# A change to a kernel

A Trainium2 kernel in raw Bass. Each change is traced through the code before it is run; then its result is given, and at the end why.

## The inputs

From the reference program:

~~~python
kernel_name = 'mk_gnn_preln_d4_gnn_r32_c6fd5d'
~~~

The reference program's inputs, by name, type and shape:

~~~text
x: float32 [3125, 64]
src: int32 [103125]
dst: int32 [103125]
edge_attr_64: float32 [103125, 64]
edge_attr_64_n2: float32 [103125, 64]
edge_type_8: int32 [103125]
edge_weight: float32 [103125]
L0_gnn_W_self: float32 [2, 64, 64]
L0_gnn_W_neigh: float32 [2, 64, 64]
L0_gnn_b_neigh: float32 [2, 64]
L1_gnn_a_mu0: float32 [64]
L1_gnn_a_ls0: float32 [64]
L1_gnn_a_mu1: float32 [64]
L1_gnn_a_ls1: float32 [64]
L1_gnn_W0: float32 [64, 64]
L1_gnn_b0: float32 [64]
L1_gnn_W1: float32 [64, 64]
L1_gnn_b1: float32 [64]
L2_gnn_W1l: float32 [64, 320]
L2_gnn_b1l: float32 [320]
L2_gnn_W1r: float32 [64, 320]
L2_gnn_b1r: float32 [320]
L2_gnn_att1: float32 [5, 64]
L2_gnn_bias1: float32 [64]
L2_gnn_W2l: float32 [64, 320]
L2_gnn_b2l: float32 [320]
L2_gnn_W2r: float32 [64, 320]
L2_gnn_b2r: float32 [320]
L2_gnn_att2: float32 [5, 64]
L2_gnn_bias2: float32 [64]
L2_gnn_Wfc: float32 [64, 64]
L2_gnn_bfc: float32 [64]
L3_gnn_W1: float32 [8, 64, 64]
L3_gnn_Q1: float32 [8, 64, 4]
L3_gnn_K1: float32 [8, 64, 4]
L3_gnn_b1: float32 [64]
L3_gnn_W2: float32 [8, 64, 64]
L3_gnn_Q2: float32 [8, 64, 4]
L3_gnn_K2: float32 [8, 64, 4]
L3_gnn_b2: float32 [64]
~~~

## The kernel

This version passes the check below. Parts that the changes do not touch are left out, as marked.

~~~python
import concourse.bass as bass
from concourse import mybir
from concourse.alu_op_type import AluOpType as ALU
from contextlib import ExitStack
F32 = mybir.dt.float32
BF16 = mybir.dt.bfloat16
I32 = mybir.dt.int32
ACT = mybir.ActivationFunctionType
AX = mybir.AxisListType.X
P = 128
N = 3125
E = 103125
D = 64
BN = 125
NB = N // BN
# ... lines 16 to 18 left out
NS = NT * P
EP = 125
HALF = 8
K = 4
U = K * HALF
TURNS = NCH // U
GROUPS = NCH // HALF
PAIR = 2 * HALF
NG = NS // HALF
PER = 7
FETCH = 2
FIVE = 5
BANK = 512
# ... lines 32 to 37 stand in the diff
TINY = 1e-16
SLOPE = 0.2
FAR = -1e30
SRC, SRC_TYPE, DLOC, WEIGHT, SRC_LO, SRC_HI, TYPE, SRC_FIFTH = range(8)
assert NCH * C >= E + NB * C and NCH % U == 0 and NS >= NCH
def build(nc, io, out):
    ctx = ExitStack()
    with ctx:
        phase = [0]
        def sb(name, shape, dt=F32, stack=ctx, side=None):
            return stack.enter_context(nc.sbuf_tensor(f"{name}_{phase[0]}", shape, dt, side=side))
        def pb(name, shape, dt=F32, stack=ctx):
            return stack.enter_context(nc.psum_tensor(f"{name}_{phase[0]}", shape, dt))
        def sem(name):
            return ctx.enter_context(nc.semaphore(name))
        meta = io["edge_fields"]
        chunk_row_dram = nc.dram_tensor("chunk_rows", [3, NS], I32, kind="Internal").ap()
# ... lines 55 to 61 stand in the diff
        stash_a = nc.dram_tensor("stash_a", [NG, P, HALF * (HA * D + HA)], F32, kind="Internal").ap()
        stash_r = nc.dram_tensor("stash_r", [NG, P, HALF * (D + HR)], F32, kind="Internal").ap()
        X = sb("X", [BN, NB, D])
        H = sb("H", [BN, NB, D])
        ident = sb("ident", [P, P])
        ident_b = sb("ident_b", [P, P], BF16)
# ... lines 68 to 72 left out
        att_bc = sb("att_bc", [P, 2, HA * D])
        w2 = sb("w2", [D + 1, 4, HA * D])
# ... lines 75 to 79 left out
        src_all = sb("src_all", [P, NS], I32)
# ... lines 81 to 93 left out
        def link(ins):
            steps[0] += 1
            ins.then_inc(dve_step, 1)
            nc.vector.wait_ge(dve_step, steps[0])
# ... lines 98 to 122 left out
        NW = 5
# ... lines 124 to 130 left out
        def norm(act, dve, part_of, st_tiles, scale=None):
# ... lines 132 to 146 left out
            if scale is not None:
                link(v.tensor_tensor(var[:, :], var[:, :], scale, ALU.mult))
            for g in range(NB // NW):
                some = slice(NW * g, NW * (g + 1))
                v.scalar_tensor_tensor(H[:, some, :], cen[:, some, :], 0.0, var[:, some].unsqueeze(2).to_broadcast([BN, NW, D]),
                                       ALU.max, ALU.mult).then_inc(rows_ready.sem, 1)
        def write_rows(sp):
            for g in range(NB // NW):
                sp.wait_ge(rows_ready.sem, rows_ready.at(g + 1))
                for some in PARTS:
                    sp.dma_start(node_table.rearrange("(p b) f -> p (b f)", p=BN)[some, NW * g * D:NW * (g + 1) * D],
                                 H[some, NW * g:NW * (g + 1), :].rearrange("p b f -> p (b f)")).then_inc(nodes_written.sem, 16)
            sp.wait_ge(nodes_written.sem, nodes_written.at(32 * (NB // NW)))
        st = ExitStack()
        with st:
# ... lines 162 to 179 left out
            be = sb("be", [P, 3, NT], F32, st)
# ... lines 181 to 186 left out
            base = sb("base", [P, NT], F32, st)
# ... lines 188 to 204 left out
            with nc.Block() as block:
                @block.sync
                def _(sp):
                    for some in PARTS:
                        sp.dma_start(dst_l[some, :], io["dst"].rearrange("(p k) -> p k", p=EP)[some, :]).then_inc(s_dst, 16)
                    for some in PARTS:
                        sp.dma_start(X[some, :, :], io["x"].rearrange("(b p) f -> p b f", p=BN)[some, :, :]).then_inc(s_rows, 16)
# ... lines 212 to 249 left out
                def _(pool):
# ... lines 251 to 258 left out
                    for t in range(NT):
                        pool.indirect_dma_start(got[:, t, :, :].rearrange("p c a -> p (c a)"), None, meta,
                                                bass.IndirectOffsetOnAxis(e0i[:, t:t + 1], 0)).then_inc(s_got, 16)
# ... lines 262 to 278 left out
                def _(act):
                    act.wait_ge(s_rowsT, 1)
                    nc.scalar.activation(rows7[:, :, :], ps_row[0:NT, 0:3 * P].rearrange("t (k c) -> t k c", k=3),
                                         ACT.Copy).then_inc(s_rowsC, 1)
                    norm(act, None, "scalar", norm_tiles)
                    for a, slot in enumerate(ORDER):
# ... lines 285 to 287 left out
                        nc.scalar.activation(dest, ps_turn[:, a % 2, 0:NS], ACT.Copy).then_inc(s_slotC, 1)
# ... lines 289 to 293 left out
                def _(dve):
# ... lines 295 to 327 left out
                    link(v.scalar_tensor_tensor(e0c[:, :], cid[:, :], float(C), padc[:, :], ALU.mult, ALU.subtract))
                    link(v.tensor_tensor(nv[:, :], endc[:, :], e0c[:, :], ALU.subtract))
                    v.tensor_scalar(e0i[:, :], e0c[:, :], float(E), None, ALU.min).then_inc(s_idx, 1)
                    link(v.tensor_scalar(be[:, 1, :], e0c[:, :], float(E - 1), None, ALU.min))
                    link(v.tensor_scalar(be[:, 2, :], be[:, 0, :], float(D + 1), None, ALU.mult))
                    for b in range(PER, NB, PER):
                        link(v.tensor_scalar(later[:, :], be[:, 0, :], float(b), float(BANK - PER * (D + 1)), ALU.is_ge, ALU.mult))
# ... lines 335 to 337 left out
                    v.tensor_scalar(base[:, :], be[:, 0, :], float(BN), -1.0, ALU.mult, ALU.add).then_inc(s_idx, 1)
# ... lines 339 to 354 left out
                    link(v.tensor_scalar(lo_i[:, :, :], a_src, -float(BN // 2), 1.0 / BN, ALU.add, ALU.mult))
                    link(v.tensor_copy(high, lo_i[:, :, :]))
                    link(v.scalar_tensor_tensor(low, high, -float(BN), a_src, ALU.mult, ALU.add))
                    for beyond, edge, by in ((ALU.is_lt, 0.0, -1.0), (ALU.is_ge, float(BN), 1.0)):
                        link(v.tensor_scalar(over[:, :, :], low, edge, by, beyond, ALU.mult))
                        link(v.tensor_tensor(high, high, over[:, :, :], ALU.add))
                        link(v.scalar_tensor_tensor(low, over[:, :, :], -float(BN), low, ALU.mult, ALU.add))
                    table_row = fin[:, SRC, :, :]
                    link(v.scalar_tensor_tensor(table_row, low, float(NB), high, ALU.mult, ALU.add))
                    dve.sem_inc(s_slotA, 1)
                    v.scalar_tensor_tensor(fin[:, SRC_TYPE, :, :], table_row, float(R), fields[:, 2, :, :], ALU.mult, ALU.add).then_inc(s_slotA, 1)
# ... lines 366 to 368 left out
                    link(v.tensor_scalar(fifth, high, float(FIVE), None, ALU.is_ge))
                    for b in range(2, FIVE):
                        link(v.scalar_tensor_tensor(fifth, high, float(FIVE * b), fifth, ALU.is_ge, ALU.add))
                    dve.sem_inc(s_slotA, 1)
                    v.scalar_tensor_tensor(over[:, :, :], fifth, -float(FIVE * BN), a_src, ALU.mult, ALU.add).then_inc(s_over, 1)
# ... lines 374 to 413 left out
        index_kept = Counted("index_kept")
# ... lines 415 to 429 left out
        chunk_done = Counted("chunks_done", U)
# ... lines 431 to 442 left out
        def blocks_of(chunk, n, row=None, most=NB - 1):
            return nc.values_load_multi_w_load_instructions(
                (rows[0:1, 0, :] if row is None else row)[:, bass.ds(chunk, n)], engines=[mybir.EngineType.PE], min_val=0, max_val=most,
                skip_runtime_bounds_check_because="blocks are counted below NB")[1]
        def group_of(k):
            return slice(HALF * k, HALF * (k + 1))
        def chunks_free(engine, i, k):
            engine.wait_ge(chunk_done.sem, chunk_done.at((i - 1) * U + HALF * (k + 1)))
        def rows_free(pool, i, k):
            chunks_free(pool, i, k)
            pool.sem_inc(pool_seen, 1)
            pool.wait_ge(stashed[k].sem, stashed[k].at(16 * i))
        def keep_index(act, IDX, index, i, k):
            nc.scalar.activation(IDX[:, k, :], index[:, bass.ds(i * U + HALF * k, HALF)], ACT.Copy).then_inc(index_kept.sem, 1)
        def gather_loop(pool, G, width, table, IDX, free, count=HALF):
            with pool.Fori(0, TURNS) as i:
                for k in range(K):
                    free(pool, i, k)
                    pool.sem_inc(pool_seen, 1)
                    pool.wait_ge(index_kept.sem, index_kept.at(K * i + k + 1))
                    pool.sem_inc(pool_seen, 1)
                    for q in range(count):
                        pool.indirect_dma_start(G[:, HALF * k + q, 0:width], None, table,
                                                bass.IndirectOffsetOnAxis(IDX[:, k, q:q + 1], 0)
                                                ).then_inc(gathered[k].sem, 16)
        def make_onehots(S, i, k, pos):
            return nc.vector.tensor_tensor(
                S[:, group_of(k), :], pos[:, 0:BN].unsqueeze(1).to_broadcast([P, HALF, BN]),
                dloc[:, bass.ds(i * U + HALF * k, HALF)].unsqueeze(2).to_broadcast([P, HALF, BN]), ALU.is_equal)
        def load_onehots(sp, S, i, k):
            sp.dma_start(S[:, group_of(k), :].rearrange("p c d -> p (c d)"),
                         onehots_dram[bass.ds(K * i + k, 1), :, :].rearrange("o p r -> (o p) r")).then_inc(onehots_in[k].sem, 16)
        def zero_sums(ps, zero, banks):
            for k in range(banks):
                nc.tensor.matmul(ps[:, k * BANK:(k + 1) * BANK], zero[:, 0:P], zero[:, :], start=True, stop=True)
        def sum_chunk(ps_sum, S, j, M, width, at):
            return nc.tensor.matmul(ps_sum[0:BN, bass.ds(at, width)], S[:, j, :], M,
# ... lines 480 to 491 left out
        def dense(cat, k, pieces, take, before=None, after=None, sp_program=None, between=None, act_between=None, also=None, slices=None):
            phase[0] += 1
            es = ExitStack()
            with es:
# ... lines 496 to 498 left out
                with nc.Block() as block:
# ... lines 500 to 545 left out
                    def _(act):
                        for b in range(NB):
# ... lines 548 to 550 left out
                            nc.scalar.activation(catT[0:k, b % 2, 0:BN], ps_t[0:k, b % 2, 0:BN], ACT.Copy).then_inc(copied_b.sem, 1)
# ... lines 552 to 582 left out
        def make_ids(ids):
            for a in range(FIVE):
                last = nc.vector.tensor_scalar(ids[:, a:a + 1], part[:, 0:1], float(BN * a), None, ALU.add)
            link(last)
        def load_low_row(sp, LR, i, k, fetch=FETCH):
# ... lines 588 to 611 left out
        def pick_rows(dve, HI, BR, ps_G, G, i, k, fetch=FETCH, rows_of=None):
# ... lines 613 to 636 left out
        def weighted_sums(CAT, inv_deg, has, hist):
            phase[0] += 1
            es = ExitStack()
            with es:
                IDX = sb("index", [P, K, HALF], I32, es)
                W = sb("weights", [P, K, HALF], F32, es)
                G = sb("gathered_rows", [P, U, D], F32, es)
# ... lines 644 to 666 left out
                with nc.Block() as block:
# ... lines 668 to 682 left out
                    def _(act):
# ... lines 684 to 686 left out
                        with act.Fori(0, TURNS) as i:
                            for k in range(K):
# ... lines 689 to 693 left out
                                else:
                                    act.wait_ge(onehots_in[k].sem, onehots_in[k].at(16 * i + 16))
                                    nc.scalar.activation(SN[:, group_of(k), :], S[:, group_of(k), :], ACT.Copy).then_inc(narrow_made.sem, 1)
                                    act.wait_ge(turned.sem, turned.at(n + 1))
                                    act.wait_ge(stashed[k].sem, stashed[k].at(16 * i))
                                    nc.scalar.activation(ST[0:BN, group_of(k), :], ps_T[0:BN, :, :], ACT.Copy).then_inc(turned_copied.sem, 1)
# ... lines 700 to 702 left out
                                nc.scalar.activation(W[:, k, :], weight_all[:, bass.ds(i * U + HALF * k, HALF)], ACT.Copy).then_inc(weights_kept.sem, 1)
# ... lines 704 to 706 left out
                                for q in range(HALF):
                                    last = nc.scalar.activation(M[:, HALF * k + q, 0:D], G[:, HALF * k + q, :], ACT.Copy,
                                                                scale=W[:, k, q:q + 1])
# ... lines 710 to 811 left out
        def attribute_sums(AGG, attr, mu, spread, norm_in):
            phase[0] += 1
            es = ExitStack()
            with es:
                IDX = sb("index", [P, K, HALF], I32, es)
                G = sb("gathered_rows", [P, U, D], F32, es)
# ... lines 818 to 833 left out
                with nc.Block() as block:
                    def load_attributes(queue, engine, i, k, q):
# ... lines 836 to 838 left out
                        for r in range(4):
                            queue.dma_start(A[:, HALF * k + q + r, :], attr[bass.ds(first[r], C), :]).then_inc(attr_loaded[k].sem, 16)
# ... lines 841 to 860 left out
                    def _(dve):
# ... lines 862 to 870 left out
                        def turn(i, last_turn):
                            for k in range(K):
# ... lines 873 to 883 left out
                                v.tensor_tensor(M[:, group_of(k), :], G[:, group_of(k), :], ps_A[:, :, :], ALU.mult).then_inc(msg_made.sem, 1)
# ... lines 885 to 987 left out
        def segments_phase():
            phase[0] += 1
            es = ExitStack()
            with es:
# ... lines 992 to 1002 left out
                with nc.Block() as block:
                    @block.vector
                    def _(dve):
                        v = nc.vector
                        link(v.tensor_copy(ends[:, 0, :, :], key[:, :, 0].unsqueeze(2).to_broadcast([P, NT, HA])))
                        v.tensor_copy(ends[:, 1, :, :], key[:, :, C - 1].unsqueeze(2).to_broadcast([P, NT, HA])).then_inc(ends_made, 1)
# ... lines 1009 to 1077 left out
        def softmax_phase(SCORE, heads, leaky, with_self, masks, last_at=None):
            phase[0] += 1
            es = ExitStack()
            with es:
# ... lines 1082 to 1084 left out
                W = sb("running", [P, heads, NS], F32, es)
                B = sb("running_back", [P, heads, NS], F32, es)
                edge = sb("edge", [P, heads, NT], F32, es)
                row = sb("row", [heads, NS], F32, es)
# ... lines 1089 to 1099 left out
                with nc.Block() as block:
# ... lines 1101 to 1135 left out
                    def _(act):
                        for n, (tile, h) in enumerate(fields):
                            act.wait_ge(sm_turned_in.sem, sm_turned_in.at(n + 1))
                            nc.scalar.activation(tile[:, h, :], ps_t[:, n % 2, 0:NS], ACT.Copy).then_inc(sm_copied_in.sem, 1)
                        if with_self:
# ... lines 1141 to 1146 left out
                            for h in range(heads):
                                act.wait_ge(sm_log_made.sem, sm_log_made.at(h + 1))
                                nc.scalar.activation(W[:, h, :], W[:, h, :], ACT.Exp, scale=-1.0).then_inc(sm_seed_made.sem, 1)
# ... lines 1150 to 1261 left out
        def load_turned(sp, ST, i, k):
            sp.dma_start(ST[:, group_of(k), :].rearrange("p c s -> p (c s)"),
                         turned_dram[bass.ds(K * i + k, 1), :, :].rearrange("o p r -> (o p) r")).then_inc(loaded[k].sem, 16)
        def stash_group(queue, G, width, stash, i, k):
            queue.wait_ge(gathered[k].sem, gathered[k].at(16 * HALF * (i + 1)))
            queue.sem_inc(sp_seen if width > 2 * D else act_seen, 1)
            queue.dma_start(stash[bass.ds(K * i + k, 1), :, :].rearrange("o p r -> (o p) r"),
                            G[:, group_of(k), 0:width].rearrange("p c f -> p (c f)")).then_inc(stashed[k].sem, 16)
        def pair_scores(SCORE, XR, l, masks):
            phase[0] += 1
            FA = HA * D
            GW = FA + HA
            PW = FA + 2 * HA
            QD = 4
            QT = U // QD
            PT = U // 2
# ... lines 1278 to 1280 left out
            with es:
                IDX = sb("index", [P, K, HALF], I32, es)
                G = sb("gathered_rows", [P, U, GW], F32, es)
                ST = sb("onehots_turned", [P, U, P], BF16, es)
                WIDE = U // 2
                SW = sb("onehots_wide", [P, WIDE, P], F32, es)
                Z = sb("z", [P, ZB, QD, GW], F32, es)
                RED = sb("scores_quad", [P, 2, QD, HA], F32, es)
# ... lines 1289 to 1291 left out
                with nc.Block() as block:
                    @block.sync
                    def _(sp):
                        def turn(i, last_turn):
                            for k in range(K):
# ... lines 1297 to 1301 left out
                                for e in range(PAIRS):
# ... lines 1303 to 1305 left out
                                    sp.dma_start(stash_a[bass.ds(K * i + k, 1), :, 2 * e * GW:2 * (e + 1) * GW].rearrange("o p r -> (o p) r"),
                                                 G[:, j:j + 2, :].rearrange("p c f -> p (c f)")).then_inc(stashed[k].sem, 16)
# ... lines 1308 to 1311 left out
                            turn(i, False)
                        turn(TURNS - 1, True)
                        for k in range(K):
                            sp.wait_ge(stashed[k].sem, stashed[k].at(16 * PAIRS * TURNS))
                    @block.gpsimd
                    def _(pool):
                        def added_and_stashed(pool, i, k):
# ... lines 1319 to 1325 stand in the diff
                            nc.tensor.nop().then_inc(c.sem, c.credit)
                        with pe.Fori(0, TURNS) as i:
                            for m in range(PT):
                                n = PT * i + m
                                if m % 8 == 0:
                                    at = blocks_of(i * U + 2 * m, PAIR)
                                pe.wait_ge(widened.sem, widened.at(n + 1))
                                pe.wait_ge(z_made.sem, z_made.at(n + 1 - ZP))
                                pe.wait_ge(self_kept.sem, self_kept.at(n + 1 - ZP))
                                for q in range(2):
                                    j = 2 * m + q
                                    last = nc.tensor.matmul(ps_Z[:, m % ZP, q, 0:PW], SW[0:BN, j % WIDE, :],
                                                            XR[:, bass.ds(at[j % PAIR] * PW, PW)], start=True, stop=True)
                                last.then_inc(dest_made.sem, 1)
                    @block.scalar
                    def _(act):
                        for k in range(K):
                            keep_index(act, IDX, src_all, 0, k)
                        def widen(i, m):
                            i, m = i + m // PT, m % PT
                            j = 2 * m
                            if m % 4 == 0:
                                act.wait_ge(loaded[m // 4].sem, loaded[m // 4].at(16 * i + 16))
                            nc.scalar.activation(SW[0:BN, j % WIDE:j % WIDE + 2, :], ST[0:BN, j:j + 2, :], ACT.Copy).then_inc(widened.sem, 1)
                        def turn(i, last_turn):
                            for m in range(PT):
                                act.wait_ge(dest_made.sem, dest_made.at(PT * i + m + 1))
                                nc.scalar.activation(SCORE[:, bass.ds(i * U + 2 * m, 2), HA:2 * HA], ps_Z[:, m % ZP, :, GW:PW],
                                                     ACT.Copy).then_inc(self_kept.sem, 1)
                                if not (last_turn and m >= PT - 4):
                                    widen(i, m + 4)
                                if m % 4 == 3:
                                    act.wait_ge(gathered[m // 4].sem, gathered[m // 4].at(16 * HALF * (i + 1)))
                                    keep_index(act, IDX, src_all, i + 1, m // 4)
                        for m in range(4):
                            widen(0, m)
                        with act.Fori(0, TURNS - 1) as i:
                            turn(i, False)
                        turn(TURNS - 1, True)
                    @block.vector
                    def _(dve):
                        v = nc.vector
                        def add(i, p):
# ... lines 1369 to 1373 left out
                            for e in range(2):
                                j = QD * p + 2 * e
                                dve.wait_ge(self_kept.sem, self_kept.at(2 * n + e + 1))
                                v.tensor_tensor(Z[:, p % ZB, 2 * e:2 * e + 2, :], G[:, j:j + 2, :], ps_Z[:, (2 * p + e) % ZP, :, 0:GW], ALU.add).then_inc(z_made.sem, 1)
# ... lines 1378 to 1385 left out
                        def score(i, p):
                            dve.wait_ge(reduced.sem, reduced.at(QT * i + p + 1))
                            v.tensor_tensor(SCORE[:, bass.ds(i * U + QD * p, QD), 0:HA], RED[:, p % 2, :, :], Z[:, p % ZB, :, FA:GW], ALU.add).then_inc(scored.sem, 1)
# ... lines 1389 to 1412 left out
                index_kept.over(GROUPS + K)
                for c in (mult_made, reduced, scored):
                    c.over(NCH // QD)
        def relation_scores(SCORE, XQ, src_type, types, fifths, l, masks):
            phase[0] += 1
            FR = D + HR
# ... lines 1419 to 1421 left out
            with es:
                IDX = sb("index", [P, K, HALF], I32, es)
                G = sb("gathered_rows", [P, U, FR], F32, es)
                ST = sb("onehots_turned", [P, U, P], BF16, es)
# ... lines 1426 to 1447 left out
                with nc.Block() as block:
# ... lines 1449 to 1465 left out
                    def _(pool):
                        gather_loop(pool, G, FR, rel_table, IDX, rows_free, LAST_J)
                    @block.tensor
                    def _(pe):
# ... lines 1470 to 1484 left out
                        def turn(i, last_turn):
                            for k in range(K):
                                n = K * i + k
                                if k % 2 == 0:
                                    at = blocks_of(i * U + HALF * k, PAIR)
# ... lines 1490 to 1515 left out
                    def _(act):
                        def keep_turned(i, k):
# ... lines 1518 to 1521 left out
                            nc.scalar.activation(XT[:, k % 2, :], ps_X[0:D, 0:P], ACT.Copy).then_inc(rows_kept.sem, 1)
                        def turn(i, last_turn):
                            for k in range(K):
# ... lines 1525 to 1529 left out
                                act.dma_start(stash_r[bass.ds(K * i + k, 1), :, :].rearrange("o p r -> (o p) r"),
                                              G[:, group_of(k), :].rearrange("p c f -> p (c f)")).then_inc(stashed[k].sem, 16)
# ... lines 1532 to 1542 left out
                    def _(dve):
                        v = nc.vector
                        def types_at(i, k):
                            i, k = i + k // K, k % K
                            v.tensor_tensor(T1[:, k, :, :], thrice[:, :].unsqueeze(1).to_broadcast([P, HALF, 3 * R]),
                                            types[:, bass.ds(i * U + HALF * k, HALF)].unsqueeze(2).to_broadcast([P, HALF, 3 * R]), ALU.is_equal).then_inc(leaky_made.sem, 1)
                        def pick_type(i, k):
# ... lines 1550 to 1559 left out
                            v.tensor_reduce(G[:, HALF * k + LAST_J, :], WB[:, :, :], AX, ALU.add).then_inc(row_typed.sem, 1)
# ... lines 1561 to 1564 left out
                        def turn(i, last_turn):
                            for k in range(K):
# ... lines 1567 to 1585 left out
                                v.tensor_tensor(SCORE[:, bass.ds(i * U + HALF * k, HALF), :], RED[:, k, :, :],
                                                G[:, group_of(k), D:FR], ALU.add).then_inc(chunk_done.sem, HALF)
# ... lines 1588 to 1611 left out
        def shared_sums(SUM, SCORE, heads, width, stash, with_self, last_load=None, last_at=None):
            phase[0] += 1
            out_w = D + heads
            HT = 4
# ... lines 1616 to 1618 left out
            with es:
                G = sb("kept_rows", [P, HT * HALF, width], F32, es)
# ... lines 1621 to 1623 left out
                DH = heads - 2
                SH = sb("shares_half", [P, 2, HALF, heads - DH], F32, es) if with_self else None
# ... lines 1626 to 1629 left out
                with nc.Block() as block:
                    @block.sync
                    def _(sp):
                        def load_rows(i, h):
                            sp.dma_start(G[:, HALF * h:HALF * (h + 1), :].rearrange("p c f -> p (c f)"),
                                         stash[bass.ds(HT * i + h, 1), :, :].rearrange("o p r -> (o p) r")).then_inc(arrived[h].sem, 16)
# ... lines 1636 to 1658 left out
                    def _(dve):
                        v = nc.vector
                        v.memset(zero[:, :], 0.0).then_inc(ready, 1)
                        with dve.Fori(0, LT) as i:
                            for h in range(HT):
                                n = HT * i + h + 1
                                half = slice(HALF * h, HALF * (h + 1))
                                share = SCORE[:, bass.ds(HALF * (HT * i + h), HALF), :]
# ... lines 1667 to 1670 left out
                                if with_self:
                                    dve.wait_ge(msg_made.sem, msg_made.at(n - 2))
                                    v.tensor_tensor(PR[:, h % 2, :, 0:DH, :], G[:, half, 0:DH * D].rearrange("p c (h f) -> p c h f", f=D),
                                                    share[:, :, 0:DH].unsqueeze(3).to_broadcast([P, HALF, DH, D]), ALU.mult).then_inc(mult_made.sem, 1)
                                    v.tensor_tensor(M[:, half, D:out_w], share[:, :, heads:2 * heads],
                                                    last_at[:, bass.ds(HALF * (HT * i + h), HALF)].unsqueeze(2).to_broadcast([P, HALF, heads]),
# ... lines 1677 to 1685 left out
                                else:
                                    v.tensor_scalar(M[:, half, D:out_w], share, 1.0, None, ALU.mult).then_inc(own_copied.sem, 1)
                                    v.tensor_tensor(M[:, half, 0:D].rearrange("p c (h f) -> p c h f", h=heads),
                                                    G[:, half, 0:D].rearrange("p c (h f) -> p c h f", h=heads),
# ... lines 1690 to 1692 left out
                    if with_self:
                        @block.scalar
                        def _(act):
                            with act.Fori(0, LT) as i:
                                for h in range(HT):
                                    act.wait_ge(msg_made.sem, msg_made.at(HT * i + h - 1))
                                    nc.scalar.activation(SH[:, h % 2, :, :], SCORE[:, bass.ds(HALF * (HT * i + h), HALF), DH:heads], ACT.Copy).then_inc(shares_kept.sem, 1)
                                    act.wait_ge(shares_kept.sem, shares_kept.at(HT * i + h + 1))
                                    act.wait_ge(arrived[h].sem, arrived[h].at(16 * i + 16))
                                    for q in range(HALF):
                                        for k in range(DH, heads):
                                            nc.scalar.activation(PR[:, h % 2, q, k, :], G[:, HALF * h + q, k * D:(k + 1) * D], ACT.Copy,
                                                                 scale=SH[:, h % 2, q, k - DH:k - DH + 1]).then_inc(act_multiplied.sem, 1)
# ... lines 1706 to 1744 left out
        for l in range(2):
            FA = HA * D
            GW = FA + HA
            PW = FA + 2 * HA
            ls = ExitStack()
            with ls:
                phase[0] += 1
                SCORE = sb("score", [P, NS, 2 * HA], F32, ls)
                LAST_AT = sb("last_at", [P, NS], F32, ls)
                xs = ExitStack()
                with xs:
                    XR = sb("xr", [BN, NB * PW], F32, xs)
                    XRv = XR[:, :].rearrange("p (b f) -> p b f", f=PW)
                    BG = 5
                    xt = ExitStack()
                    with xt:
                        XLg = sb("xl", [BN, 2, BG, GW], F32, xt)
                        TMP = sb("own_z", [BN, BG, GW], F32, xt)
                        own_red = sb("own_red", [BN, BG, HA], F32, xt)
                        att_l = sb("att_above", [BN, FA], F32, xt)
                        WA = sb("weights_att", [P, 2, GW], F32, xt)
                        xl_stored = once("xl_stored")
                        def before(dve):
                            v = nc.vector
                            link(v.tensor_scalar(att_l[:, :], att_bc[0:BN, l, :], 1.0 - SLOPE, None, ALU.mult))
                            link(v.memset(WA[:, :, :], 0.0))
                            for k in range(2):
                                link(v.tensor_copy(WA[0:D + 1, k, 0:FA], w2[:, 2 * l + k, :]))
                                link(v.tensor_tensor(TMP[0:D + 1, 0, 0:FA], WA[0:D + 1, k, 0:FA], att_bc[0:D + 1, l, :], ALU.mult))
                                link(v.tensor_reduce(WA[0:D + 1, k, FA:GW], TMP[0:D + 1, 0, 0:FA].rearrange("p (h f) -> p h f", f=D), AX, ALU.add))
                                link(v.tensor_scalar(WA[0:D + 1, k, FA:GW], WA[0:D + 1, k, FA:GW], SLOPE, None, ALU.mult))
                        def take(dve, b, ps):
                            g = b // BG
                            if b % BG == 0 and g >= 2:
                                dve.wait_ge(xl_stored, 32 * (g - 1))
                            return nc.vector.tensor_copy(XLg[:, g % 2, b % BG, :], ps[:, 0, 0:GW])
                        def take_xr(act, b, ps_o):
                            for of in (b - 1, b) if b == NB - 1 else (b - 1,) if b > 0 else ():
                                act.wait_ge(multiplied_b.sem, multiplied_b.at(of + 1))
                                nc.scalar.activation(XRv[:, of, 0:GW], ps_o[0:BN, of % 2, 1, 0:GW], ACT.Copy).then_inc(xr_taken.sem, 1)
                        def between(dve, b):
                            if b % BG != BG - 1:
                                return
                            v = nc.vector
                            g = b // BG
                            xl, xr = XLg[:, g % 2, :, :], XRv[:, g * BG:(g + 1) * BG, :]
                            dve.wait_ge(xr_taken.sem, xr_taken.at(b + 1))
                            dve.wait_ge(taken_b.sem, taken_b.at(b + 1))
                            link(v.tensor_tensor(TMP[:, :, :], xl, xr[:, :, 0:GW], ALU.add))
                            link(v.scalar_tensor_tensor(TMP[:, :, 0:FA], TMP[:, :, 0:FA], 0.0, att_l[:, :].unsqueeze(1).to_broadcast([BN, BG, FA]), ALU.max, ALU.mult))
                            link(v.tensor_reduce(own_red[:, :, :], TMP[:, :, 0:FA].rearrange("p b (h f) -> p b h f", f=D), AX, ALU.add))
                            link(v.tensor_tensor(xr[:, :, GW:PW], own_red[:, :, :], TMP[:, :, FA:GW], ALU.add))
                        def store(sp, l=l):
                            if l == 0:
                                sp.wait_ge(masks_stored, 32)
                            for g in range(NB // BG):
                                if g >= 1:
# ... lines 1802 to 1809 stand in the diff
                        xr_taken.over(NB)
                    if l == 0:
                        until_stored.close()
                    if hold is not None:
                        hold.close()
                    kept = ExitStack()
                    masks = sb("masks", [P, 4, NS], F32, kept, "right")
                    pair_scores(SCORE, XR, l, masks)
                softmax_phase(SCORE, HA, False, True, masks, LAST_AT)
                kept.close()
                hold = ExitStack()
                SUM = sb("sums", [BN, NB, D + HA], F32, hold, "right")
                XL = sb("xl_again", [BN, NB, GW], F32, hold, "right")
                lone = sb("lone", [BN, NB], F32, hold, "right")
# ... lines 1824 to 1830 stand in the diff
                    v = nc.vector
                    if g == 0:
                        link(v.tensor_scalar(lone[:, :], deg_in[:, :], 0.0, None, ALU.is_equal))
                        link(v.tensor_tensor(SUM[:, :, D:], SUM[:, :, D:], lone[:, :].unsqueeze(2).to_broadcast([BN, NB, HA]), ALU.add))
                        dve.wait_ge(xl_back, 32)
                    some = slice(NW * g, NW * (g + 1))
                    heads = XL[:, some, 0:FA].rearrange("p b (h f) -> p b h f", f=D)
                    link(v.tensor_tensor(heads, heads, SUM[:, some, D:].unsqueeze(3).to_broadcast([BN, NW, HA, D]), ALU.mult))
# ... lines 1839 to 1841 left out
                    link(v.tensor_tensor(heads[:, :, 0, :], heads[:, :, 0, :], SUM[:, some, 0:D], ALU.add))
                    link(v.scalar_tensor_tensor(heads[:, :, 0, :], heads[:, :, 0, :], 1.0 / HA,
                                                bc_n[:, 4 + l, :].unsqueeze(1).to_broadcast([BN, NW, D]), ALU.mult, ALU.add))
                    link(v.tensor_scalar(H[:, some, :], heads[:, :, 0, :], 0.0, None, ALU.max))
# ... lines 1846 to 1851 left out
        with AGG_s:
            def take(dve, b, ps):
                v = nc.vector
                return v.tensor_tensor(H[:, b, :], ps[:, 0, 0:D], bc_n[:, 6, :], ALU.add)
# ... lines 1856 to 1860 left out
        for l in range(2):
            FR = D + HR
            ls = ExitStack()
            with ls:
# ... lines 1865 to 1867 left out
                with xs:
                    XQ = sb("query_parts", [BN, NB * 3 * R * HR], BF16, xs)
                    XQv = XQ[:, :].rearrange("p (b s f) -> p b s f", s=3, f=R * HR)
                    xt = ExitStack()
                    with xt:
                        T3 = sb("rel_rows", [BN, NB, R, FR], F32, xt)
                        Q3 = sb("queries", [BN, NB * R * HR], F32, xt)
                        Q3v = Q3[:, :].rearrange("p (b f) -> p b f", b=NB)
                        rel_stored = once("rel_stored")
                        def take(dve, b, ps, T3=T3, Q3v=Q3v):
                            v = nc.vector
                            v.tensor_copy(T3[:, b, :, 0:D], ps[:, 0, :].rearrange("p (r f) -> p r f", f=D))
                            v.tensor_copy(T3[:, b, :, D:FR], ps[:, 1, 0:R * HR].rearrange("p (r h) -> p r h", h=HR))
                            return v.tensor_copy(Q3v[:, b, :], ps[:, 1, R * HR:2 * R * HR])
                        def between(dve, b, XQv=XQv, Q3v=Q3v):
# ... lines 1883 to 1885 left out
                            some = slice(b + 1 - NW, b + 1)
                            dve.wait_ge(taken_b.sem, taken_b.at(b + 1))
                            for k in range(3):
                                link(v.tensor_copy(XQv[:, some, k, :], Q3v[:, some, :]))
                                if k < 2:
                                    link(v.tensor_tensor(Q3v[:, some, :], Q3v[:, some, :], XQv[:, some, k, :], ALU.subtract))
                        def store(sp, T3=T3, rel_stored=rel_stored):
                            for g in range(NB // NW):
                                sp.wait_ge(taken_b.sem, taken_b.at(NW * (g + 1)))
                                for some in PARTS:
                                    sp.dma_start(rel_table.rearrange("(p b r) w -> p (b r w)", p=BN, r=R)[some, NW * g * R * FR:NW * (g + 1) * R * FR],
                                                 T3[some, NW * g:NW * (g + 1), :, :].rearrange("p b r w -> p (b r w)")).then_inc(rel_stored, 16)
# ... lines 1898 to 1921 left out
        with nc.Block() as block:
            @block.sync
            def _(sp):
                for some in PARTS:
                    sp.dma_start(out.rearrange("(b p) f -> p b f", p=BN)[some, :, :], X[some, :, :]).then_inc(s_out, 16)
# ... lines 1927 to 1929 left out
def kernel(**inputs):
# ... lines 1931 to 1936 left out
    def give(name, a):
        a = _np.ascontiguousarray(a)
        arrays[f"in_{name}_dram"] = a
        io[name] = nc.dram_tensor(f"in_{name}_dram", a.shape, _mybir.dt.from_np(a.dtype), kind="ExternalInput").ap()
# ... lines 1941 to 1953 left out
    out = nc.dram_tensor("out_0_dram", (N, D), F32, kind="ExternalOutput").ap()
# ... lines 1955 to 1957 left out
~~~

## The check

Each version is built for the chip and then run in the instruction-level simulator with its race detector on. The run must end, and the outputs must be finite and agree with the reference within bounds. A version can fail by a data race, a semaphore race, a deadlock, NaN or inf, wrong values, a read of memory that it has not written, or a refusal by the build. The simulator fills memory that was never written with NaN and refuses most reads of bytes that still belong to an earlier tile.

## Change 1, to the kernel above

~~~diff
--- before.py
+++ after.py
@@ -32,6 +32,7 @@
 R = 8
 HA = 5
 HR = 4
+ROW_PITCH = 384
 DR = D // HR
 PARTS = (slice(0, 112), slice(112, BN))
 EPS = 1e-5
@@ -55,7 +56,7 @@
         low_rows = nc.dram_tensor("low_rows", [NG, HALF, C], F32, kind="Internal").ap()
         types_dram = nc.dram_tensor("types", [P, 3, NS], I32, kind="Internal").ap()
         node_table = nc.dram_tensor("node_table", [N, D], F32, kind="Internal").ap()
-        xl_table = nc.dram_tensor("xl_table", [N, HA * D + HA], F32, kind="Internal").ap()
+        xl_table = nc.dram_tensor("xl_table", [N, ROW_PITCH], F32, kind="Internal").ap()
         rel_table = nc.dram_tensor("rel_table", [N * R, D + HR], F32, kind="Internal").ap()
         turned_dram = nc.dram_tensor("onehots_turned", [NG, P, HALF * P], BF16, kind="Internal").ap()
         onehots_dram = nc.dram_tensor("onehots_kept", [NG, P, HALF * BN], F32, kind="Internal").ap()
@@ -1319,7 +1320,7 @@
                             pool.wait_ge(z_made.sem, z_made.at(4 * (K * (i - 1) + k + 1)))
                             pool.sem_inc(pool_seen, 1)
                             pool.wait_ge(stashed[k].sem, stashed[k].at(16 * PAIRS * i))
-                        gather_loop(pool, G, GW, xl_table, IDX, added_and_stashed)
+                        gather_loop(pool, G, GW, xl_table[:, 0:GW], IDX, added_and_stashed)
                     @block.tensor
                     def _(pe):
                         for c in (z_made, self_kept, scored, *stashed):
@@ -1802,8 +1803,8 @@
                                     sp.wait_ge(xl_stored, 32 * g)
                                 sp.wait_ge(taken_b.sem, taken_b.at((g + 1) * BG))
                                 for some in PARTS:
-                                    sp.dma_start(xl_table.rearrange("(p b) f -> p (b f)", p=BN)[some, g * BG * GW:(g + 1) * BG * GW],
-                                                 XLg[some, g % 2, :, :].rearrange("p b f -> p (b f)")).then_inc(xl_stored, 16)
+                                    sp.dma_start(xl_table.rearrange("(p b) f -> p b f", p=BN)[some, g * BG:(g + 1) * BG, 0:GW],
+                                                 XLg[some, g % 2, :, :]).then_inc(xl_stored, 16)
                             sp.wait_ge(xl_stored, 32 * (NB // BG))
                         dense(H[:, :, :], D, [WA[:, 0, :], WA[:, 1, :]], take, before, None, store, between, take_xr, xr_taken,
                               slices=own_rows)
@@ -1824,7 +1825,7 @@
                 xl_back = once("xl_back")
                 def load_xl(sp, XL=XL, xl_back=xl_back):
                     for some in PARTS:
-                        sp.dma_start(XL[some, :, :].rearrange("p b f -> p (b f)"), xl_table.rearrange("(p b) f -> p (b f)", p=BN)[some, :]).then_inc(xl_back, 16)
+                        sp.dma_start(XL[some, :, :], xl_table.rearrange("(p b) f -> p b f", p=BN)[some, :, 0:GW]).then_inc(xl_back, 16)
                 shared_sums(SUM, SCORE, HA, GW, stash_a, True, load_xl, LAST_AT)
                 phase[0] += 1
                 def own_rows(dve, g, SUM=SUM, XL=XL, lone=lone, xl_back=xl_back, l=l):
~~~

### Trace

1. Hunks in order.
   - Hunk 1 adds the constant `ROW_PITCH = 384`.
   - Hunk 2 declares DRAM `xl_table` as [N, 384] instead of [N, 325].
   - Hunk 3 gives `gather_loop` the view `xl_table[:, 0:GW]`.
   - Hunk 4 stores `XLg` through a three-dimensional view limited to columns 0:GW, on `xl_stored`.
   - Hunk 5 reloads `XL` through the same kind of view, on `xl_back`.

2. Constants: HA = 5 and D = 64, so HA*D + HA = 325. Both definitions `GW = FA + HA` give 325. The pitch of 384 float32 is 1536 bytes; the used part is 1300 bytes. Columns 325..383 are never written. The table grows from 3125*1300 = 4,062,500 to 3125*1536 = 4,800,000 bytes, in DRAM only. No SBUF or PSUM tile changes size. `ROW_PITCH` stands at module level before `build`, so the name exists at its use.

3. Do the store's shapes agree? `"(p b) f -> p b f"` with p = 125 gives [125, 25, 384]. For g = 0 and the first part the slice is [112, 5, 325]; the source `XLg[some, g % 2, :, :]` is [112, 5, 325]. Part two is [13, 5, 325] on both sides. Trip g = 2 covers b 10..14, and g = 4 covers b 20..24, the last blocks. Table row p*25 + b lands at element (p*25 + b)*384, columns 0..324. All 3125 rows are written once, with no overlap between groups.

4. Could the new DMA form break a descriptor rule? The SBUF partition remains dimension 0 and later dimensions stay inside the row. The innermost DRAM run is 325 contiguous elements. With slowest dimension 112 on both sides, k is 16, giving 112*5/16 = 35 runs per engine. The 13-partition part uses k = 13 and 5 runs each. The reload has 112*25/16 = 175 runs per engine. Even with rows of 1300 bytes split further, these are far below the 65,535 that the Trainium skill's DMA page sets as the limit.

5. Do the semaphore counts still hold? Each group still issues two DMAs with `then_inc(xl_stored, 16)`, so 32 per group. The store waits `32 * g`, starting at 32 for g = 1, and ends on `sp.wait_ge(xl_stored, 32 * (NB // BG))` = 160. `take` waits `32 * (g - 1)` before reusing a slot: group 2 waits 32 and group 4 waits 96. More descriptors lengthen the DMA, while completion still means the full count has landed. Slot g % 2 is therefore free when rewritten.

6. Does the reload see written bytes? `load_xl` reads `[some, :, 0:GW]`: [112, 25, 325] and [13, 25, 325], equal to `XL[some, :, :]`. Each row maps to the same `(p b)` order as the store. The consumer still has `dve.wait_ge(xl_back, 32)`, matching two DMAs. No padding column enters `XL`.

7. The gather: `pool.indirect_dma_start(G[:, HALF * k + q, 0:width], None, table, bass.IndirectOffsetOnAxis(IDX[:, k, q:q + 1], 0))`, width = 325. Index 0 must read element 0, index 1 element 384, index 3124 element 1,199,616, ending at 1,199,940, inside 1,200,000. The view starts at offset 0 and its axis 0 has step 384. If the builder multiplied the index by the view's inner shape, 325, index 1 would begin at element 325, inside the unwritten padding, and NaN would be read. Which multiplier is used appears in no printed line, and the Trainium skill does not say. The `meta` gather passes a plain table, so it does not settle the point. As written, the view carries its own step, and offset on axis 0 of that view means 384.

8. Does the gather's completion change? Its destination is still 128 partitions by 325, and SWDGE posts 16 in all. `gathered[k]` receives 8*16 = 128 per turn, matching `gathered[m // 4].at(16 * HALF * (i + 1))`. `added_and_stashed` still holds the waits on `z_made` and `stashed[k]`, so `G` reuse is unchanged.

9. Does anything else depend on the table width? `stash_a` is [NG, P, 8*325], and the stash DMA moves 2*325 columns per pair from `G`, whose rows remain 325. The stash is independent of the pitch. Layer 1 rewrites the same columns after layer 0's reload; `own_rows` reads `XL` only behind `xl_back` at 32, so that reload has landed before H and the next table are made.

10. Weighing: no race, count or shape fault appears. The riskiest access is the indirect gather from the narrowed view; `xl_table[:, 0:GW]` on a [N, 384] tensor starts at zero with row step 384, which closes it if axis 0 follows the view's step. Should it not, NaN from the padding would come first. The forecast is a pass, with that reservation.

Verdict before the run: it passes the check (chance of passing: 64 in 100).

### Result

The version was refused by the build.

~~~text
AssertionError: indirect_dma_start: the indexed AP [[384, 3125], [1, 325]] (in_ when in_offset is given, out when out_offset is given) must be contiguous. The chip reads each indexed row at base + index * (product of the sizes after the offset axis) and ignores the AP's strides. Index a contiguous view instead, for example flatten the tensor and multiply the indices by the real row stride.
  line 1818, in build: pair_scores(SCORE, XR, l, masks)
  line 1317, in pair_scores: @block.gpsimd
  line 1323, in _: gather_loop(pool, G, GW, xl_table[:, 0:GW], IDX, added_and_stashed)
  line 466, in gather_loop: pool.indirect_dma_start(G[:, HALF * k + q, 0:width], None, table,
~~~

## Trying a fix

The message refuses the indexed AP [[384, 3125], [1, 325]]: the chip steps by index times the product of sizes after the offset axis and ignores strides. `xl_table[:, 0:GW]` in the `gather_loop` call makes that product 325, while rows lie 384 elements apart, so index 1 would start at element 325, in padding. Step 7 raised this multiplier but settled on the view's own step. A repair that keeps the pitch, the indices and `G` as they are must index a contiguous AP whose rows hold 384 elements and still move 325. Passing the whole `xl_table` does that, since `G[:, HALF * k + q, 0:width]` stays 325 wide. Flattening would need scaled indices, and widening `G` more SBUF. The other printed gathers pass unnarrowed tables; the store and reload are plain DMAs.

~~~diff
--- before.py
+++ after.py
@@ -1321,5 +1321,5 @@
                             pool.sem_inc(pool_seen, 1)
                             pool.wait_ge(stashed[k].sem, stashed[k].at(16 * PAIRS * i))
-                        gather_loop(pool, G, GW, xl_table[:, 0:GW], IDX, added_and_stashed)
+                        gather_loop(pool, G, GW, xl_table, IDX, added_and_stashed)
                     @block.tensor
                     def _(pe):
~~~

The whole table is contiguous, with 384 elements after axis 0, so index 3124 starts at 1,199,616 and 325 elements end inside the table. Counts and tile sizes stay as they were. The risk is a destination narrower than the indexed row: the transfer must take its length from `G`. The `meta` gather, whose destination likely spans several rows, suggests that it does, so a pass is more likely than not. Chance of passing: 77 in 100.

The patched version passed the check.

The run confirms that the whole `xl_table`, rows of 384 read into 325 columns of `G`, builds and gives right values in the simulator; it was not run on a chip. The patch cures the fault for the check and keeps the padded pitch, the store and the reload, with no order added. The forecast's "likely" about the `meta` gather was a guess at left-out lines. No hunk was tested alone.

## Why change 1 failed

An indirect DMA steps by index times the product of the indexed operand's sizes after the offset axis, so the build accepts only a contiguous operand. The rule comes from the message. Before the change the table was `[N, HA * D + HA]` and was passed whole, so that product was also the distance between rows.

On a chip. The build refuses this version, so no program exists and nothing reaches a chip.

The trace in hindsight. Step 7 went wrong. It set out both readings, then closed with "As written, the view carries its own step, and offset on axis 0 of that view means 384". The view does carry a step of 384, as the message prints, but no printed line supported the second half of that sentence; it assumed that an indirect DMA honours the stride of its indexed view as a plain access does.

The mismatch itself was in print: `[N, ROW_PITCH]` against `[:, 0:GW]`. The step had said that the `meta` gather, with a plain table, does not settle the point, which should have lowered the forecast.

Step 10 repeats the condition and still forecasts a pass. It also names NaN as the first failure, where the build refuses earlier. The counts in steps 5 and 8 hold. In the patched version the width of the transfer is still set by the slice of `G`, and the row pitch by the table.

To carry over. When a change pads a table or narrows the view that `indirect_dma_start` indexes, compare the product of the view's sizes after the offset axis with the view's own step on that axis (325 against 384 in the refused view, 384 against 384 in the patched one). If they differ, the indexed view is not contiguous and the build refuses it. Equality on that axis alone is not enough, since the message asks that the whole indexed view be contiguous.
